# A change to a kernel

A Trainium2 kernel in raw Bass. Each change is traced through the code before it is run; then its result is given, and at the end why.

## The inputs

From the reference program:

~~~python
kernel_name = 'mk_macaron_d2_jaxref_r8_5c5668'
~~~

The reference program's inputs, by name, type and shape:

~~~text
L0_attn_x: float32 [4, 512, 128]
L0_attn_W_q: float32 [1024, 128]
L0_attn_W_k: float32 [1024, 128]
L0_attn_W_v: float32 [1024, 128]
L0_attn_W_o: float32 [128, 1024]
L0_ffn_Wg: float32 [128, 8]
L0_ffn_bg: float32 [8]
L0_ffn_W1: float32 [8, 128, 512]
L0_ffn_b1: float32 [8, 512]
L0_ffn_W2: float32 [8, 512, 128]
L0_ffn_b2: float32 [8, 128]
L1_attn_W_Q: float32 [128, 128]
L1_attn_W_K: float32 [128, 128]
L1_attn_W_V: float32 [128, 128]
L1_attn_W_K_prime: float32 [128, 128]
L1_attn_W_O: float32 [128, 128]
L1_attn_alpha: float32 []
L1_ffn_Wqkv: float32 [6, 128, 3072]
L1_ffn_q_scale: float32 [6, 64]
L1_ffn_k_scale: float32 [6, 64]
L1_ffn_Wo: float32 [6, 1024, 128]
L1_ffn_ln_g: float32 [6, 128]
L1_ffn_ln_b: float32 [6, 128]
L1_ffn_W1: float32 [6, 128, 682]
L1_ffn_b1: float32 [6, 682]
L1_ffn_W2: float32 [6, 341, 128]
L1_ffn_b2: float32 [6, 128]
~~~

## The kernel

This version passes the check below. Parts that the changes do not touch are left out, as marked.

~~~python
from contextlib import ExitStack
import numpy as np
import concourse.bass as bass
from concourse import mybir
ALU = mybir.AluOpType
ACT = mybir.ActivationFunctionType
AX_X = mybir.AxisListType.X
F32 = mybir.dt.float32
BF16 = mybir.dt.bfloat16
P = 128
D = 128
SEQS, T = 4, 512
TILES = T // P
NTOK = SEQS * T
LN_EPS = 1e-5
EXPERTS, HID = 8, 512
# ... lines 17 to 23 left out
FF = int(D * 4 * 2 / 3)
FBLK = -(-FF // P)
# ... lines 26 to 42 left out
def inverse_sqrt(dve, step, done, src, x, y, t, op, guard):
# ... lines 44 to 46 left out
    dve.tensor_scalar(y.bitcast(i32), x.bitcast(i32), -0.5, float(0x5F3759DF), ALU.mult, ALU.add).then_inc(step, 1)
    for k in range(3):
# ... lines 49 to 53 left out
        dve.scalar_tensor_tensor(out=y, in0=t, scalar=1.5, in1=y, op0=ALU.add, op1=ALU.mult).then_inc(step, 1)
# ... lines 55 to 62 left out
def layernorm_block(nc, M, src, dst, name, shifted=None):
    with ExitStack() as ctx:
        sem = stage_semaphores(nc, ctx, name)
        sb = lambda n, s: ctx.enter_context(nc.sbuf_tensor(f"{name}_{n}", s, F32))
        mean_full, centred, squared, var_full, step, rstd_full, out_ready, opened = (
            sem(n) for n in ("mean_full", "centred", "squared", "var_full", "step", "rstd_full", "out_ready", "opened"))
        sq = sb("sq", [P, 2, T])
        var, rstd, tmp = (sb(n, [P, SEQS, TILES]) for n in ("var", "rstd", "tmp"))
# ... lines 71 to 73 left out
        def _(pe):
            def spread(s):
                pe.wait_ge(step, NEWTON * (s + 1))
                if s >= 2:
                    pe.wait_ge(out_ready, s - 1)
                for i in range(TILES):
                    mm = pe.matmul(RSTD[s % 2][:, i * P:(i + 1) * P], rstd[:, s, i:i + 1].broadcast_to([P, P]),
                                   M.ident[:, :], start=True, stop=True)
                mm.then_inc(rstd_full, 1)
            for s in range(SEQS):
                if s >= 2:
                    pe.wait_ge(centred, s - 1)
                pe.matmul(MEAN[s % 2][:, :], M.mean_w[:, :], src[:, s * T:(s + 1) * T],
                          start=True, stop=True).then_inc(mean_full, 1)
            for s in range(SEQS):
# ... lines 89 to 91 left out
                for i in range(TILES):
                    mm = pe.matmul(VAR[s % 2][:, i:i + 1], sq[:, s % 2, i * P:(i + 1) * P], M.mean_w[:, 0:1],
                                   start=True, stop=True)
                mm.then_inc(var_full, 1)
                if s >= 1:
                    spread(s - 1)
            spread(SEQS - 1)
        if shifted is not None:
# ... lines 100 to 104 left out
        def _(act):
            for s in range(SEQS):
                act.wait_ge(centred, s + 1)
# ... lines 108 to 111 left out
        def _(dve):
            def scale(s):
                dve.wait_ge(rstd_full, s + 1)
                if shifted is None:
# ... lines 116 to 121 left out
            for s in range(SEQS):
                dve.wait_ge(mean_full, s + 1)
                dve.tensor_tensor(dst[:, s * T:(s + 1) * T], src[:, s * T:(s + 1) * T], MEAN[s % 2][:, :],
                                  ALU.subtract).then_inc(centred, 1)
            if shifted is not None:
                dve.wait_ge(opened, 2)
            for s in range(SEQS):
                dve.wait_ge(var_full, s + 1)
                inverse_sqrt(dve, step, NEWTON * s, VAR[s % 2][:, 0:TILES], var[:, s, :], rstd[:, s, :], tmp[:, s, :],
                             ALU.add, LN_EPS)
# ... lines 132 to 134 left out
def expert_block(nc, M, W, name, layers):
# ... lines 136 to 140 left out
    with ExitStack() as ctx:
# ... lines 142 to 163 left out
        prob, gate = (sb(n, [EXPERTS, NTOK]) for n in ("prob", "gate"))
        gates = nc.dram_tensor(f"{name}_gates", (EXPERTS, NTOK), F32).ap()
        spread = sb("spread", [P, 2, NTOK])
# ... lines 167 to 178 left out
        def _(sp):
# ... lines 180 to 184 left out
            def load_spread(e, s):
                sp.dma_start(spread[:, e % 2, seq(s)], gates[e:e + 1, seq(s)].broadcast_to([P, T])) \
# ... lines 187 to 190 left out
            for s in range(SEQS):
                sp.wait_ge(gate_ready, s + 1)
                sp.dma_start(gates[:, seq(s)], gate[:, seq(s)]).then_inc(gate_stored[s], 16)
# ... lines 194 to 207 left out
        def _(pe):
# ... lines 209 to 234 left out
            for s in range(SEQS):
                pe.wait_ge(gate_ready, s + 1)
                pe.matmul(ACC[s], M.b2[:, :], gate[:, seq(s)], start=True, stop=False, skip_group_check=True)
# ... lines 238 to 269 left out
        def _(pool):
# ... lines 271 to 295 left out
            for i in range(UNITS):
                if i % OF_EXPERT == 5 and i // OF_EXPERT + 1 < EXPERTS:
                    rest_of_weights(i // OF_EXPERT + 1)
                if chunk_at(i) is not None:
# ... lines 300 to 306 left out
        def _(dve):
# ... lines 308 to 330 left out
            for s in range(SEQS):
                dve.wait_ge(logits_full, s + 1)
                dve.wait_ge(prob_ready, s + 1)
                dve.scalar_tensor_tensor(out=gate[:, seq(s)], in0=ACC[s][0:EXPERTS, :], scalar=minus_bg[:, :],
                                         in1=prob[:, seq(s)], op0=ALU.is_gt, op1=ALU.mult).then_inc(gate_ready, 1)
            for i in range(UNITS):
# ... lines 337 to 340 left out
                dve.tensor_tensor(hid[:, i % HELD, :], hid[:, i % HELD, :], spread[:, e % 2, seq(s)],
# ... lines 342 to 344 left out
                if chunk_at(i) is not None:
                    cut_chunk(chunk_at(i))
            for s in range(SEQS):
                dve.wait_ge(second_done, UNITS - (SEQS - 1 - s) * HBLK)
                dve.scalar_tensor_tensor(out=M.x[:, seq(s)], in0=ACC[s], scalar=0.5, in1=M.x[:, seq(s)],
                                         op0=ALU.mult, op1=ALU.add).then_inc(x_updated, 1)
def linear_attention_block(nc, M):
    with ExitStack() as ctx:
        sem = stage_semaphores(nc, ctx, "lin")
# ... lines 354 to 427 left out
        def _(dve):
# ... lines 429 to 439 left out
            for s in range(SEQS):
                dve.wait_ge(out_full, s + 1)
                dve.tensor_tensor(M.x[:, s * T:(s + 1) * T], M.x[:, s * T:(s + 1) * T], B[s][:, :],
                                  ALU.add).then_inc(x_updated, 1)
def local_transformer_block(nc, M, W, name):
# ... lines 445 to 447 left out
    with ExitStack() as ctx:
# ... lines 449 to 456 left out
        q_rotated, z_attn, max_ready, e_ready, k_rotated, p_summed, recip_ready, p_ready = (
            sem(n) for n in ("q_rotated", "z_attn", "max_ready", "e_ready", "k_rotated", "p_summed", "recip_ready", "p_ready"))
# ... lines 459 to 466 left out
        centred, var_ready, xn_scaled, hid_ready, z_ffn = (
            sem(n) for n in ("centred", "var_ready", "xn_scaled", "hid_ready", "z_ffn"))
# ... lines 469 to 484 left out
        w2 = sb("w2", [P, FBLK * D])
        vec = sb("vec", [P, 2 * FBLK + 3])
# ... lines 487 to 500 left out
        xc, sqf, xn = sb("xc", [P, T]), sb("sqf", [P, T]), sb("xn", [P, T])
        var, rstd, vt = (sb(n, [P, TILES]) for n in ("var", "rstd", "vt"))
        gg = sb("gg", [P, FBLK, T])
        block = ctx.enter_context(nc.Block())
        pair = lambda b: M.psum[:, b:b + 2, :].rearrange("p a n -> p (a n)")
        WB, XB, YB, FB, ZB = 0, 2, 4, 6, 7
# ... lines 507 to 511 left out
        def upto(L, t, m=1):
            return L * (TS * m) + (t + 1 + CREDIT) * m
        def upto_seq(L, s, m=1):
            return L * (SEQS * m) + (s + 1 + CREDIT) * m
# ... lines 516 to 518 left out
        def lasts(t):
            return t % TILES == TILES - 1
        @block.sync
        def _(sp):
# ... lines 523 to 526 left out
            def load_wo(L):
                sp.dma_start(wo[:, :, :], W["wo"][ds(L, 1), :, :].rearrange("o p (q d) -> p (o q) d", d=D)
                             ).then_inc(wo_loaded, 16)
            def load_w1(L):
                sp.dma_start(w1[:, :], W["w1"][ds(L, 1), :, :].rearrange("o p n -> p (o n)")).then_inc(w1_loaded, 16)
            def load_w2(L):
                sp.dma_start(w2[:, :], W["w2"][ds(L, 1), :, :].rearrange("o p n -> p (o n)")).then_inc(w2_loaded, 16)
            def load_vec(L, a, b, loaded):
                sp.dma_start(vec[:, a:b], W["vec"][ds(L, 1), :, a:b].rearrange("o p n -> p (o n)")).then_inc(loaded, 16)
            def load_values(L, t):
                i, b = t % TILES, (L * TS + t) % KEPT
                sp.wait_ge(v_ready, upto(L, t))
                for c in range(2):
                    r = 64 * c
                    for w in range(1, TILES):
                        sp.dma_start(V2[r:r + 64, b, w, :], V[32 * (w - 1):32 * (w + 1), b, c, :]).then_inc(v2_loaded[i], 16)
                    sp.dma_start(V2[r + 32:r + 64, b, 0, :], V[0:32, b, c, :]).then_inc(v2_loaded[i], 16)
                    if i > 0:
                        sp.dma_start(V2[r:r + 32, b, 0, :], V[96:P, (b - 1) % KEPT, c, :]).then_inc(v2_loaded[i], 16)
            def refill(L, n):
                if n == 2:
# ... lines 548 to 562 stand in the diff
                    sp.wait_ge(ffn_full, upto_seq(L, -1))
                    sp.sem_inc(sp_passed, 1)
                    load_w2(L)
                    sp.wait_ge(z_ffn, upto_seq(L, -1))
                    sp.sem_inc(sp_passed, 1)
                    load_vec(L, 0, FBLK + 1, lin_bias_loaded)
            def step(L, n, live, later):
                load_values(L, n)
                if later:
                    refill(L, n)
                if n == 1 and live(n):
                    sp.wait_ge(tables_ready, L * 4 + 4)
                    sp.sem_inc(sp_passed, 1)
                    load_scales(L + 1)
            load_scales(0)
            load_wo(0)
            load_vec(0, 2 * FBLK + 1, 2 * FBLK + 3, norm_loaded)
            load_vec(0, FBLK + 1, 2 * FBLK + 1, gate_bias_loaded)
            load_w1(0)
            load_w2(0)
            load_vec(0, 0, FBLK + 1, lin_bias_loaded)
# ... lines 584 to 594 left out
        def _(pe):
# ... lines 596 to 673 left out
            def values(L, t, follows):
                i, b = t % TILES, (L * TS + t) % KEPT
                if follows:
                    pe.wait_ge(q_rotated, upto(L, t + 2))
                else:
                    pe.wait_ge(outT_ready, upto(L, t - 1))
                pe.wait_ge(v2_loaded[i], v2_count(L, t))
                pe.wait_ge(pt_ready, upto(L, t))
                pe.sem_inc(pe_passed, 1)
                for m in range(PAIRS // 2):
                    for w in range(TILES):
                        for j in range(2):
                            for c in range(2):
                                r, q, p = 64 * c, 32 * w, 2 * m + j
                                mm = pe.matmul(M.bank[WB + c][64 * j:64 * j + 64, m * P + q:m * P + q + 32],
                                               V2[r:r + 64, b, w, p * 64:(p + 1) * 64], PT[r:r + 64, p, q:q + 32],
                                               start=True, stop=True, skip_group_check=True)
                mm.then_inc(pv_full, 1)
            def output(L, t):
                i, s = t % TILES, t // TILES
                if t == 0:
# ... lines 695 to 718 stand in the diff
                pe.wait_ge(rstd_ready, upto_seq(L, s))
                pe.wait_ge(hid_ready, upto_seq(L, s - 1, FBLK))
                for i in range(TILES):
                    mm = pe.matmul(M.bank[FB][:, i * P:(i + 1) * P], rstd[:, i:i + 1].broadcast_to([P, P]), M.ident[:, :],
                                   start=True, stop=True)
                mm.then_inc(spread_full, 1)
            def gate(L, t, k):
                s = t // TILES
                if k == 0:
                    if t == TILES - 1:
                        pe.wait_ge(w1_loaded, L * 16 + 16)
                    pe.wait_ge(xn_ready, upto_seq(L, s))
                else:
                    pe.wait_ge(gelu_done, upto_seq(L, s, FBLK) - (FBLK - k))
                pe.matmul(M.bank[FB][0:blk(k), :], w1[:, FF + k * P:FF + k * P + blk(k)], xn[:, :],
                          start=True, stop=True).then_inc(gate_full, 1)
            def lin(L, t, k, newest):
                s = t // TILES
                if k == 0:
# ... lines 738 to 743 stand in the diff
                pe.matmul(M.bank[bank][0:blk(k), :], w1[:, k * P:k * P + blk(k)], xn[:, :],
                          start=True, stop=True).then_inc(lin_full, 1)
# ... lines 746 to 791 stand in the diff
                    scores(L, n - 1)
            pe.wait_ge(cleared, 3)
            for n in range(TS):
                step(0, n, lambda t: t >= 0)
# ... lines 796 to 802 stand in the diff
            for one in (qT_ready, kT_ready, q_squared, k_squared, exp_done, v_ready, pt_ready, outT_ready, xc_squared, xn_ready):
                act.sem_inc(one, CREDIT)
            act.sem_inc(gelu_done, CREDIT * FBLK)
            def round_tokens(L, s):
                act.wait_ge(z_cut, L * SEQS + s + 1)
                if L * SEQS + s >= 2:
                    act.wait_ge(q_full, upto(L, (s - 1) * TILES - 1))
                act.activation(z_hi[:, s % 2, :], z_bits[:, :], ACT.Copy).then_inc(z_high, 1)
            def square_q(L, t):
                act.wait_ge(q_full, upto(L, t))
                act.wait_ge(k_totalled, upto(L, t))
                act.activation(sq[:, :], W_, ACT.Square).then_inc(q_squared, 1)
            def square_k(L, t):
                act.wait_ge(k_full, upto(L, t))
                act.wait_ge(q_totalled, upto(L, t - 1))
                act.activation(sq[:, :], X_, ACT.Square).then_inc(k_squared, 1)
            def copy_v(L, t):
                act.wait_ge(v_full, upto(L, t))
                before = t - 2 if t >= 2 else t - 2 + TS
                if L or t >= 2:
                    act.wait_ge(v2_loaded[before % TILES], v2_count(L if t >= 2 else L - 1, before))
# ... lines 824 to 835 left out
            def exponential(L, t):
                act.wait_ge(e_ready, upto(L, t))
                flat = prob[:, :, :, :].rearrange("p q c k -> p (q c k)")
                act.activation(flat, flat, ACT.Exp).then_inc(exp_done, 1)
            def copy_probs(L, t):
                act.wait_ge(pt_full, upto(L, t))
                act.activation(PT[:, :, :].rearrange("p q n -> p (q n)"), X_, ACT.Copy).then_inc(pt_ready, 1)
            def square_centred(L, t):
                act.wait_ge(centred, upto_seq(L, t // TILES))
                act.activation(sqf[:, :], xc[:, :], ACT.Square).then_inc(xc_squared, 1)
            def affine(L, t):
                if t == TILES - 1:
                    act.wait_ge(norm_loaded, L * 16 + 16)
                act.wait_ge(xn_scaled, upto_seq(L, t // TILES))
                act.activation(xn[:, :], xn[:, :], ACT.Identity, scale=vec[:, 2 * FBLK + 1:2 * FBLK + 2],
                               bias=vec[:, 2 * FBLK + 2:2 * FBLK + 3]).then_inc(xn_ready, 1)
            def gelu(L, t, k):
                if k == 0 and t == TILES - 1:
                    act.wait_ge(gate_bias_loaded, L * 16 + 16)
                act.wait_ge(gate_full, upto_seq(L, t // TILES, FBLK) - (FBLK - 1 - k))
                act.activation(gg[0:blk(k), k, :], M.bank[FB][0:blk(k), :], ACT.Gelu,
                               bias=vec[0:blk(k), FBLK + 1 + k:FBLK + 2 + k]).then_inc(gelu_done, 1)
# ... lines 858 to 882 stand in the diff
                if n % TILES == 1 and L < DEPTH:
                    after, s = divmod(n // TILES + 1, SEQS)
                    if L + after < DEPTH:
                        round_tokens(L + after, s)
            round_tokens(0, 0)
            for n in range(TS):
                step(0, n, lambda t: t >= 0)
# ... lines 890 to 896 stand in the diff
            for one in (tq_full, tk_full, q_full, k_full, v_full, y_full, s_full, pt_full, pv_full, q_ready, k_ready,
                        mean_full, var_full, spread_full, ffn_full, rstd_ready):
                pool.sem_inc(one, CREDIT)
            pool.sem_inc(gate_full, CREDIT * FBLK)
            pool.sem_inc(lin_full, CREDIT * FBLK)
            def load_parts(L, k, loaded):
                pool.dma_start(w_hl[:, k, :, :], M.parted[L, :, k, :, :]).then_inc(loaded, 16)
            load_parts(0, 1, wk_loaded)
            load_parts(0, 2, wv_loaded)
            load_parts(0, 0, wq_loaded)
            pool.memset(kT[:, :, 0:WINDOW], 0.0).then_inc(cleared, 1)
            pool.memset(V2[:, :, 0, :], 0.0).then_inc(cleared, 1)
            pool.memset(minus_half[:, :], -0.5).then_inc(cleared, 1)
            pool.wait_ge(cleared, 3)
            def root(L, t):
                step = L * (TS * 9) + t * 9
                pool.wait_ge(guess_ready, upto(L, t))
                pool.tensor_tensor(rt[:, :], rn[:, :], rn[:, :], ALU.mult).then_inc(root_step, 1)
                pool.wait_ge(root_step, step + 1)
                pool.tensor_tensor(rt[:, :], rt[:, :], ssq[:, :], ALU.mult).then_inc(root_step, 1)
                pool.wait_ge(root_step, step + 2)
                pool.sem_inc(pool_passed, 1)
                pool.tensor_scalar(ru[:, :], rt[:, :], 0.375, -1.25, ALU.mult, ALU.add).then_inc(root_step, 1)
# ... lines 920 to 923 left out
                pool.tensor_scalar(ru[:, :], ru[:, :], 1.875, None, ALU.add).then_inc(root_step, 1)
# ... lines 925 to 932 left out
                pool.tensor_scalar(rt[:, :], rt[:, :], -0.5, 1.5, ALU.mult, ALU.add).then_inc(root_step, 1)
                pool.wait_ge(root_step, step + 9)
                pool.tensor_tensor(rn[:, :], rn[:, :], rt[:, :], ALU.mult).then_inc(root_ready, 1)
            def total_of(L, t, rotated, rc, rs, added):
                pool.wait_ge(rotated, upto(L, t))
                pool.tensor_tensor(rc[:, :], rc[:, :], rs[:, :], ALU.add).then_inc(added, 1)
# ... lines 939 to 941 left out
                pool.wait_ge(turned, upto(L, t - 1))
                pool.tensor_tensor(pair_major(out[:, :, :, :]), by_pair(rc[:, :]), spread_heads(rn[:, a:a + HEADS], DH),
                                   ALU.mult).then_inc(ready, 1)
            def rest_of_tokens(L, s):
                pool.wait_ge(z_cut, L * SEQS + s + 1)
                if L * SEQS + s >= 2:
                    pool.wait_ge(q_full, upto(L, (s - 1) * TILES - 1))
                pool.tensor_tensor(z_lo[:, s % 2, :], zs[:, s, 0:T], z_bits[:, :], ALU.subtract).then_inc(z_split, 1)
            def deviation(L, t):
                s = t // TILES
                step = L * (SEQS * 4) + s * 4
                pool.wait_ge(var_ready, upto_seq(L, s))
                pool.tensor_tensor(rstd[:, :], var[:, :], minus_half[:, 0:TILES], ALU.pow).then_inc(rstd_step, 1)
                pool.wait_ge(rstd_step, step + 1)
                pool.tensor_tensor(vt[:, :], rstd[:, :], rstd[:, :], ALU.mult).then_inc(rstd_step, 1)
                pool.wait_ge(rstd_step, step + 2)
                pool.tensor_tensor(vt[:, :], vt[:, :], var[:, :], ALU.mult).then_inc(rstd_step, 1)
                pool.wait_ge(rstd_step, step + 3)
                pool.sem_inc(pool_passed, 1)
                pool.tensor_scalar(vt[:, :], vt[:, :], -0.5, 1.5, ALU.mult, ALU.add).then_inc(rstd_step, 1)
# ... lines 962 to 969 stand in the diff
                if live(n - 1):
                    root(L, n - 1)
                if n == TS - 1 and L + 1 < DEPTH:
                    pool.wait_ge(k_full, upto(L, n))
                    load_parts(L + 1, 1, wk_loaded)
                if live(n - 1):
                    scaled(L, n - 1, k_added, tk_full, rc_k, HEADS, qk_k, k_ready)
                    total_of(L, n - 1, q_rotated, rc_q, rs_q, q_added)
                    scaled(L, n - 1, q_added, tq_full, rc_q, 0, qk_q, q_ready)
                if n == TS - 1 and L + 1 < DEPTH:
                    pool.wait_ge(v_full, upto(L, n))
                    load_parts(L + 1, 2, wv_loaded)
                if live(n):
                    total_of(L, n, k_rotated, rc_k, rs_k, k_added)
                if n % TILES == 2 and L < DEPTH:
# ... lines 985 to 990 stand in the diff
            for L in range(1, DEPTH):
                for n in range(TS):
                    step(L, n, lambda t: True)
            for n in range(5):
                step(DEPTH, n, lambda t: t < 0)
        @block.vector
        def _(dve):
            for one in (q_rotated, z_attn, max_ready, e_ready, k_rotated, p_summed, recip_ready, p_ready, q_totalled, k_totalled,
                        floor_ready, guess_ready, centred, var_ready, xn_scaled, z_ffn):
                dve.sem_inc(one, CREDIT)
            dve.sem_inc(hid_ready, CREDIT * FBLK)
            def factors(L):
                dve.wait_ge(scales_loaded, L * 16 + 16)
                for a in range(4):
                    dve.tensor_tensor(rot[:, a, :, :], M.tables[:, a, :, :],
                                      scales[:, a, :].rearrange("p (o d) -> p o d", o=1).broadcast_to([P, TILES, DH]),
                                      ALU.mult).then_inc(tables_ready, 1)
                dve.wait_ge(tables_ready, L * 4 + 4)
            def cut_tokens(L, s):
                dve.wait_ge(z_ffn, upto_seq(L, s - SEQS))
# ... lines 1011 to 1021 left out
            def total_squares(L, t, a, totalled):
                dve.tensor_reduce(ssq[:, a:a + HEADS], heads(sq[:, :]), AX_X, ALU.add).then_inc(totalled, 1)
# ... lines 1024 to 1027 left out
            def guess(L, t):
                dve.wait_ge(floor_ready, upto(L, t))
                dve.tensor_scalar(rn[:, :].bitcast(I32), ssq[:, :].bitcast(I32), -0.5, float(0x5F3759DF), ALU.mult,
                                  ALU.add).then_inc(guess_ready, 1)
# ... lines 1032 to 1041 left out
            def subtract(L, t):
                dve.wait_ge(max_ready, upto(L, t))
                dve.tensor_tensor(pair_major(prob[:, :, :, :]), by_pair(Y_), spread_heads(negmax[:, :], 2 * WINDOW),
                                  ALU.add).then_inc(e_ready, 1)
            def sum_probs(L, t):
                dve.wait_ge(exp_done, upto(L, t))
                dve.tensor_reduce(total[:, :].rearrange("p (c q) -> p c q", c=2), pair_major(prob[:, :, :, :]), AX_X,
                                  ALU.add).then_inc(p_summed, 1)
            def invert(L, t):
                dve.wait_ge(p_summed, upto(L, t))
                dve.reciprocal(recip[:, :], total[:, :]).then_inc(recip_ready, 1)
            def normalise(L, t):
                dve.wait_ge(recip_ready, upto(L, t))
                both = pair_major(prob[:, :, :, :])
                dve.tensor_tensor(both, both, spread_heads(recip[:, :], 2 * WINDOW), ALU.mult).then_inc(p_ready, 1)
            def add_attention(L, t):
                s, i = t // TILES % SEQS, t % TILES
                dve.wait_ge(y_full, upto(L, t))
                dve.tensor_tensor(zs[0:64, s, i * P:(i + 1) * P], zs[0:64, s, i * P:(i + 1) * P],
                                  M.bank[ZB][0:64, 0:P], ALU.add)
                dve.tensor_tensor(zs[64:P, s, i * P + 1:(i + 1) * P + 1], zs[64:P, s, i * P + 1:(i + 1) * P + 1],
                                  M.bank[ZB][64:P, 0:P], ALU.add).then_inc(z_attn, 1)
            def centre(L, t):
                s = t // TILES
                dve.wait_ge(mean_full, upto_seq(L, s))
# ... lines 1067 to 1073 stand in the diff
            def hidden(L, t, k):
                if k == 0 and t == TILES - 1:
                    dve.wait_ge(lin_bias_loaded, L * 16 + 16)
                dve.wait_ge(lin_full, upto_seq(L, t // TILES, FBLK) - (FBLK - 1 - k))
                bank = FB if k == 2 else ZB
                dve.scalar_tensor_tensor(out=gg[0:blk(k), k, :], in0=M.bank[bank][0:blk(k), :], scalar=vec[0:blk(k), k:k + 1],
                                         in1=gg[0:blk(k), k, :], op0=ALU.add, op1=ALU.mult).then_inc(hid_ready, 1)
            def add_ffn(L, t):
                s = t // TILES
                r = s % SEQS
                dve.wait_ge(ffn_full, upto_seq(L, s))
                dve.scalar_tensor_tensor(out=zs[0:64, r, 0:T], in0=M.bank[ZB][0:64, :],
                                         scalar=vec[0:64, FBLK:FBLK + 1], in1=zs[0:64, r, 0:T],
                                         op0=ALU.add, op1=ALU.add)
                dve.scalar_tensor_tensor(out=zs[64:P, r, 1:T + 1], in0=M.bank[ZB][64:P, :],
# ... lines 1089 to 1122 stand in the diff
                    maximum(L, n - 1)
                    subtract(L, n - 1)
                if n % TILES == 0 and L < DEPTH:
# ... lines 1126 to 1142 stand in the diff
            dve.scalar_tensor_tensor(out=x_out[0:64], in0=zs[0:64, :, 0:T], scalar=0.5, in1=x_out[0:64],
                                     op0=ALU.mult, op1=ALU.add)
            dve.scalar_tensor_tensor(out=x_out[64:P], in0=zs[64:P, :, 1:T + 1], scalar=0.5, in1=x_out[64:P],
                                     op0=ALU.mult, op1=ALU.add).then_inc(x_added, 1)
def full_attention_block(nc, M, W):
    GROUPS = 4 * SEQS
    SLOTS = 16
    CUT, TURN, LATER, VALUES, SUMS, BACK, OUT = 16, 18, 20, 23, 39, 43, 46
    PROJECT = -14
    FIRST, LAST = PROJECT - 2, SLOTS * GROUPS + OUT - SLOTS + 1
    SETS, KEPT = 4, 4
    HI, SELECTED, SIGNS, SUM_ROW = 3 * AD, 0, 2, 4
    with ExitStack() as ctx:
        sem = stage_semaphores(nc, ctx, "full")
        sb = lambda n, s, d=F32: ctx.enter_context(nc.sbuf_tensor(f"full_{n}", s, d))
        a_full, a_free, b_full, b_free = (sem(n) for n in ("a_full", "a_free", "b_full", "b_free"))
        values_done, values_out, mixed_ready, prepared = (
            sem(n) for n in ("values_done", "values_out", "mixed_ready", "prepared"))
        folded, parted, split_ready, low_cut, low_ready, widened, cut = (
            sem(n) for n in ("folded", "parted", "split_ready", "low_cut", "low_ready", "widened", "cut"))
        coefs = sb("coefs", [P, 2])
# ... lines 1164 to 1190 left out
        def value_step(K):
            u, k = at(K, VALUES)
            return (u, k // 8, k % 8 // 2) if u is not None and k % 2 == 0 else (None, None, None)
        a_nth, b_nth = {}, {}
        for K in range(FIRST, LAST + 1):
            u, k = at(K, 0)
            if u is not None:
                a_nth["max", u, k] = len(a_nth)
            for name, offset in (("turn", TURN), ("sums", SUMS), ("back", BACK), ("out", OUT)):
                if begins(K, offset) is not None:
                    a_nth[name, begins(K, offset)] = len(a_nth)
            u, k = at(K, LATER)
            if u is not None:
# ... lines 1204 to 1206 left out
            if u is not None and u % 4 == 0:
                b_nth["v", u // 4] = len(b_nth)
            for y in range(3):
                if begins(K, PROJECT + 2 * y) is not None:
# ... lines 1211 to 1222 left out
        def _(pe):
# ... lines 1224 to 1235 left out
            for K in range(FIRST, LAST + 1):
                u, k = at(K, 0)
                u2, j = at(K, LATER)
                if u2 is not None and j == 0:
                    pe.wait_ge(a_free, a_nth["turn", u2] + 1)
                if u is not None:
# ... lines 1242 to 1245 left out
                for e in range(2):
                    if u is not None:
# ... lines 1248 to 1252 left out
                    if u2 is not None:
# ... lines 1254 to 1259 left out
                if u is not None and u % 4 == 0:
# ... lines 1261 to 1266 left out
                for y in range(3):
                    u = begins(K, PROJECT + 2 * y)
                    if u is not None:
# ... lines 1270 to 1274 left out
                if u is not None:
# ... lines 1276 to 1286 left out
                if u is not None:
# ... lines 1288 to 1293 left out
                if u is not None:
# ... lines 1295 to 1301 left out
                if u is not None:
# ... lines 1303 to 1309 left out
                if u is not None:
# ... lines 1311 to 1314 left out
        def _(act):
            act.wait_ge(M.full_loaded, 16 * M.full_dmas)
            act.wait_ge(prepared, 6)
            for K in range(FIRST, LAST + 1):
                u, j = at(K, LATER)
                if u is not None:
# ... lines 1321 to 1328 left out
                if u is not None and u % 4 == 0:
# ... lines 1330 to 1333 left out
                for y in range(3):
                    u = begins(K, PROJECT + 2 * y)
                    if u is not None:
# ... lines 1337 to 1347 left out
                if u is not None and kb == TILES - 1:
# ... lines 1349 to 1353 left out
        def _(pool):
            pool.memset(lowest[:, :, :, :], 0.0).then_inc(prepared, 1)
            for K in range(FIRST, LAST + 1):
                for y in range(3):
                    u = begins(K, PROJECT + 2 * y)
                    if u is not None:
# ... lines 1360 to 1366 left out
                        pool.tensor_tensor(qkk[:, u % KEPT, y, :], high[:, m % 2, :], rest[:, m % 2, :],
                                           ALU.add).then_inc(split_ready, 1)
                u = begins(K, SUMS)
                if u is not None:
# ... lines 1371 to 1375 left out
                if u is not None:
                    pool.wait_ge(a_free, a_nth["back", u] + 1)
                    pool.tensor_tensor(mixed[:, :], part[:, 0, :], part[:, 1, :], ALU.add).then_inc(mixed_ready, 1)
        @block.vector
        def _(dve):
# ... lines 1381 to 1383 left out
            dve.tensor_scalar(other[:, :], M.sel[:, SUM_ROW:SUM_ROW + 1], -1.0, 1.0, ALU.mult, ALU.add)
            dve.tensor_scalar(coefs[:, 1:2], M.alpha[:, :], -1.0, 1.0, ALU.mult, ALU.add)
# ... lines 1386 to 1389 left out
            dve.tensor_tensor(coefs[:, :], coefs[:, :], M.sel[:, SUM_ROW:SUM_ROW + 1].broadcast_to([P, 2]), ALU.add).then_inc(prepared, 1)
# ... lines 1391 to 1397 left out
            for K in range(FIRST, LAST + 1):
                u, k = at(K, 0)
                if u is not None:
# ... lines 1401 to 1405 left out
                for y in range(3):
                    u = begins(K, PROJECT + 2 * y + 1)
                    if u is not None:
# ... lines 1409 to 1415 left out
                if u is not None:
# ... lines 1417 to 1425 left out
                if u is not None:
                    n = a_nth["turn", u]
                    dve.wait_ge(a_full, n + 1)
                    dve.tensor_tensor(shifted[:, u % 2, :], qkk[:, u % KEPT, 0, :], B[A_PAIRS[n % 2][0]], ALU.add).then_inc(a_free, 1)
                u = begins(K, SUMS)
                if u is not None:
# ... lines 1432 to 1437 left out
                if u is not None:
# ... lines 1439 to 1445 left out
                if u is not None:
                    n, s = a_nth["out", u], u // 4
                    dve.wait_ge(a_full, n + 1)
                    dve.tensor_tensor(M.x[:, s * T:(s + 1) * T], M.x[:, s * T:(s + 1) * T], B[A_PAIRS[n % 2][0]],
                                      ALU.add).then_inc(a_free, 1)
def program(nc, A, out):
    M = Shared()
    with ExitStack() as ctx:
        sb = lambda n, s, d=F32: ctx.enter_context(nc.sbuf_tensor(n, s, d))
        sem = lambda n: ctx.enter_context(nc.semaphore(n))
        M.psum = ctx.enter_context(nc.psum_tensor("psum", [P, 8, 512], F32))
        M.bank = [M.psum[:, b, :] for b in range(8)]
        M.x = sb("x", [P, NTOK])
        M.zs = sb("zs", [P, SEQS, T + 2])
        M.ident = sb("ident", [P, P])
        M.ident16 = sb("ident16", [P, P], BF16)
        M.mean_w = sb("mean_w", [P, P])
        M.tables = sb("tables", [P, 4, TILES, DH])
        mask32 = sb("mask32", [P, 2, 2 * WINDOW])
        M.mask = sb("mask", [P, 2, 2 * WINDOW], BF16)
        M.sel = sb("sel", [P, 5])
        M.alpha = sb("alpha", [P, 1])
        M.parted = nc.dram_tensor("parted", (DEPTH, P, 3, 2, INNER), F32).ap()
        x_loaded, const_loaded, consts = sem("x_loaded"), sem("const_loaded"), sem("consts")
        M.moe_loaded, M.lin_loaded, M.full_loaded, stored = (
            sem("moe_loaded"), sem("lin_loaded"), sem("full_loaded"), sem("stored"))
        early = ctx.enter_context(ExitStack())
        M.xh = early.enter_context(nc.sbuf_tensor("xh_early", [P, NTOK], F32))
        with ExitStack() as moe:
# ... lines 1475 to 1484 left out
            with nc.Block() as block:
# ... lines 1486 to 1500 left out
                def _(dve):
                    dve.memset(M.mean_w[:, :], 1.0 / D).then_inc(consts, 1)
# ... lines 1503 to 1554 left out
def layout(I):
    c = np.ascontiguousarray
    I = {k: np.asarray(v) for k, v in I.items()}
    pairs = lambda w: c(w.reshape(LIN_HEADS // 2, P, D).transpose(1, 0, 2).reshape(P, -1))
    L1 = "L1_ffn_"
    b1, vecs = I[L1 + "b1"], np.zeros((DEPTH, P, 2 * FBLK + 3), np.float32)
    w2 = np.zeros((DEPTH, P, FBLK, D), np.float32)
    for k in range(FBLK):
        n = blk(k)
        vecs[:, :n, k] = b1[:, k * P:k * P + n]
        vecs[:, :n, FBLK + 1 + k] = b1[:, FF + k * P:FF + k * P + n]
        w2[:, :n, k] = I[L1 + "W2"][:, k * P:k * P + n]
    for j, n in ((FBLK, "b2"), (2 * FBLK + 1, "ln_g"), (2 * FBLK + 2, "ln_b")):
# ... lines 1568 to 1604 left out
~~~

## The check

Each version is built for the chip and then run in the instruction-level simulator with its race detector on. The run must end, and the outputs must be finite and agree with the reference within bounds. A version can fail by a data race, a semaphore race, a deadlock, NaN or inf, wrong values, a read of memory that it has not written, or a refusal by the build. The simulator fills memory that was never written with NaN and refuses most reads of bytes that still belong to an earlier tile. The race detector takes semaphore waits and drains, with what follows from them, as order. Queue order serves between TensorE's matmuls and transposes, except in the row-tile case below; on another engine it does not order a compute instruction's write after an earlier compute instruction's read, whatever the distance. It also counts as data races, when nothing orders them, two engines on one PSUM bank and 32-partition quadrant, reads included; two matmuls from different row tiles of one tiling mode into one bank and quadrant; and two Pool instructions in which different Q7 cores both read or both write the same 16 partitions, the cores being counted from each operand's start partition. A wait on an engine's compute instruction covers its earlier compute instructions. Most reads of SBUF or PSUM bytes last written under another tensor's name are refused, padding included.

## Change 1, to the kernel above

~~~diff
--- before.py
+++ after.py
@@ -548,15 +548,15 @@
                     sp.wait_ge(y_full, upto(L, -1))
                     sp.sem_inc(sp_passed, 1)
                     load_wo(L)
-                if n == 4:
+                if n == 5:
                     sp.wait_ge(xn_ready, upto_seq(L, -1))
                     sp.sem_inc(sp_passed, 1)
                     load_vec(L, 2 * FBLK + 1, 2 * FBLK + 3, norm_loaded)
-                if n == 6:
+                if n == 7:
                     sp.wait_ge(gelu_done, upto_seq(L, -1, FBLK))
                     sp.sem_inc(sp_passed, 1)
                     load_vec(L, FBLK + 1, 2 * FBLK + 1, gate_bias_loaded)
-                if n == 7:
+                if n == 8:
                     sp.wait_ge(lin_full, upto_seq(L, -1, FBLK))
                     sp.sem_inc(sp_passed, 1)
                     load_w1(L)
@@ -695,24 +695,27 @@
                     pe.wait_ge(wo_loaded, L * 16 + 16)
                 pe.wait_ge(outT_ready, upto(L, t))
                 if i == 0:
-                    pe.wait_ge(var_ready, upto_seq(L, s - 1))
+                    pe.wait_ge(centred, upto_seq(L, s - 1))
                 elif i == 1:
                     pe.wait_ge(z_ffn, upto_seq(L, s - 2))
                 elif i == 2:
                     pe.wait_ge(z_attn, upto(L, t - 1))
                 else:
-                    pe.wait_ge(hid_ready, upto_seq(L, s - 1, FBLK) - 1)
+                    pe.wait_ge(hid_ready, upto_seq(L, s - 1, FBLK) - 2)
                 for p in range(PAIRS):
                     mm = pe.matmul(M.bank[ZB][:, 0:P], wo[:, p, :], outT[:, p // (PAIRS // 2), p % (PAIRS // 2), :],
                                    start=(p == 0), stop=(p == PAIRS - 1))
                 mm.then_inc(y_full, 1)
             def mean(L, t):
                 pe.wait_ge(z_attn, upto(L, t))
+                pe.wait_ge(hid_ready, upto_seq(L, t // TILES - 1, FBLK) - 1)
                 pe.matmul(M.bank[ZB], M.mean_w[:, :], zs[:, t // TILES % SEQS, 0:T], start=True, stop=True).then_inc(mean_full, 1)
-            def variance(L, t):
+            def variance(L, t, newest):
                 pe.wait_ge(xc_squared, upto_seq(L, t // TILES))
+                pe.wait_ge(z_attn, upto(L, newest))
                 for i in range(TILES):
-                    mm = pe.matmul(M.bank[ZB][:, i:i + 1], sqf[:, i * P:(i + 1) * P], M.mean_w[:, 0:1], start=True, stop=True)
+                    mm = pe.matmul(M.bank[ZB][:, i * P:(i + 1) * P], sqf[:, i * P:(i + 1) * P], M.mean_w[:, :],
+                                   start=True, stop=True)
                 mm.then_inc(var_full, 1)
             def spread(L, t):
                 s = t // TILES
@@ -738,6 +741,7 @@
                     pe.wait_ge(z_attn, upto(L, newest))
                 elif k == 1:
                     pe.wait_ge(hid_ready, upto_seq(L, s, FBLK) - 2)
+                    pe.wait_ge(z_attn, upto(L, newest))
                 else:
                     pe.wait_ge(gelu_done, upto_seq(L, s, FBLK))
                 bank = FB if k == 2 else ZB
@@ -746,46 +750,47 @@
             def last_matmul(L, t, newest):
                 if t == TILES - 1:
                     pe.wait_ge(w2_loaded, L * 16 + 16)
-                pe.wait_ge(z_attn, upto(L, newest))
+                if newest is not None:
+                    pe.wait_ge(var_ready, upto_seq(L, newest // TILES))
                 pe.wait_ge(hid_ready, upto_seq(L, t // TILES, FBLK))
                 for k in range(FBLK):
                     mm = pe.matmul(M.bank[ZB], w2[0:blk(k), k * D:(k + 1) * D], gg[0:blk(k), k, :],
                                    start=(k == 0), stop=(k == FBLK - 1))
                 mm.then_inc(ffn_full, 1)
             def step(L, n, live):
+                newest = n - 4 if live(n - 4) else -1
                 if live(n):
                     project_k(L, n, live(n - 3))
+                if live(n - 4):
+                    output(L, n - 4)
                 if live(n - 3):
                     values(L, n - 3, live(n - 1))
-                if live(n - 5) and lasts(n - 5):
-                    spread(L, n - 5)
                 if live(n - 6) and lasts(n - 6):
-                    gate(L, n - 6, 1)
-                if live(n - 4) and lasts(n - 4):
-                    variance(L, n - 4)
+                    spread(L, n - 6)
                 if live(n - 7) and lasts(n - 7):
-                    lin(L, n - 7, 1, None)
+                    gate(L, n - 7, 1)
                 if live(n):
                     project_v(L, n, live(n - 2))
-                if live(n - 3):
-                    output(L, n - 3)
-                if live(n):
                     project_q(L, n, live(n - 3))
+                if live(n - 5) and lasts(n - 5):
+                    variance(L, n - 5, newest)
+                if live(n - 8) and lasts(n - 8):
+                    lin(L, n - 8, 1, newest)
                 if live(n - 1):
                     turn_k(L, n - 1, live(n))
                     turn_q(L, n - 1, live(n))
+                if live(n - 7) and lasts(n - 7):
+                    lin(L, n - 7, 0, newest)
                 if live(n - 6) and lasts(n - 6):
-                    lin(L, n - 6, 0, n - 3 if live(n - 3) else -1)
-                if live(n - 5) and lasts(n - 5):
-                    gate(L, n - 5, 0)
+                    gate(L, n - 6, 0)
+                if live(n - 8) and lasts(n - 8):
+                    lin(L, n - 8, 2, newest)
+                if live(n - 9) and lasts(n - 9):
+                    last_matmul(L, n - 9, n - 5 if live(n - 5) else None)
                 if live(n - 7) and lasts(n - 7):
-                    lin(L, n - 7, 2, None)
-                if live(n - 8) and lasts(n - 8):
-                    last_matmul(L, n - 8, n - 3 if live(n - 3) else -1)
-                if live(n - 6) and lasts(n - 6):
-                    gate(L, n - 6, 2)
-                if live(n - 3) and lasts(n - 3):
-                    mean(L, n - 3)
+                    gate(L, n - 7, 2)
+                if live(n - 4) and lasts(n - 4):
+                    mean(L, n - 4)
                 if live(n - 2):
                     turn_probs(L, n - 2, live(n - 1))
                 if live(n - 1):
@@ -796,7 +801,7 @@
             for L in range(1, DEPTH):
                 for n in range(TS):
                     step(L, n, lambda t: True)
-            for n in range(8):
+            for n in range(9):
                 step(DEPTH, n, lambda t: t < 0)
         @block.scalar
         def _(act):
@@ -858,25 +863,25 @@
             def step(L, n, live):
                 if live(n - 3):
                     copy_probs(L, n - 3)
-                if live(n - 4) and lasts(n - 4):
-                    square_centred(L, n - 4)
-                if live(n - 6) and lasts(n - 6):
-                    gelu(L, n - 6, 0)
+                if live(n - 5) and lasts(n - 5):
+                    square_centred(L, n - 5)
+                if live(n - 7) and lasts(n - 7):
+                    gelu(L, n - 7, 0)
                 if live(n):
                     square_k(L, n)
+                if live(n - 2):
+                    exponential(L, n - 2)
                 if live(n - 3):
                     copy_out(L, n - 3)
-                if live(n - 2):
-                    exponential(L, n - 2)
-                if live(n - 5) and lasts(n - 5):
-                    affine(L, n - 5)
-                if live(n - 6) and lasts(n - 6):
-                    gelu(L, n - 6, 1)
                 if live(n - 7) and lasts(n - 7):
-                    gelu(L, n - 7, 2)
+                    gelu(L, n - 7, 1)
+                if live(n - 8) and lasts(n - 8):
+                    gelu(L, n - 8, 2)
                 if live(n):
                     copy_v(L, n)
                     square_q(L, n)
+                if live(n - 6) and lasts(n - 6):
+                    affine(L, n - 6)
                 if live(n - 1):
                     copy_k(L, n - 1)
                     copy_q(L, n - 1)
@@ -890,7 +895,7 @@
             for L in range(1, DEPTH):
                 for n in range(TS):
                     step(L, n, lambda t: True)
-            for n in range(8):
+            for n in range(9):
                 step(DEPTH, n, lambda t: t < 0)
         @block.gpsimd
         def _(pool):
@@ -962,8 +967,6 @@
                 pool.wait_ge(rstd_step, step + 4)
                 pool.tensor_tensor(rstd[:, :], rstd[:, :], vt[:, :], ALU.mult).then_inc(rstd_ready, 1)
             def step(L, n, live):
-                if live(n - 5) and lasts(n - 5):
-                    deviation(L, n - 5)
                 if n == 0 and 0 < L < DEPTH:
                     pool.wait_ge(q_full, upto(L, -1))
                     load_parts(L, 0, wq_loaded)
@@ -985,6 +988,8 @@
                     after, s = divmod(n // TILES + 1, SEQS)
                     if L + after < DEPTH:
                         rest_of_tokens(L + after, s)
+                if live(n - 5) and lasts(n - 5):
+                    deviation(L, n - 5)
             rest_of_tokens(0, 0)
             for n in range(TS):
                 step(0, n, lambda t: t >= 0)
@@ -1067,7 +1072,7 @@
                 dve.tensor_tensor(xc[:, :], zs[:, s % SEQS, 0:T], M.bank[ZB], ALU.subtract).then_inc(centred, 1)
             def take_variance(L, t):
                 dve.wait_ge(var_full, upto_seq(L, t // TILES))
-                dve.tensor_scalar(var[:, :], M.bank[ZB][:, 0:TILES], LN_EPS, None, ALU.add).then_inc(var_ready, 1)
+                dve.tensor_scalar(var[:, :], M.bank[ZB].rearrange("p (i n) -> p i n", n=P)[:, :, 0], LN_EPS, None, ALU.add).then_inc(var_ready, 1)
             def rescale(L, t):
                 dve.wait_ge(spread_full, upto_seq(L, t // TILES))
                 dve.tensor_tensor(xn[:, :], xc[:, :], M.bank[FB], ALU.mult).then_inc(xn_scaled, 1)
@@ -1089,34 +1094,38 @@
                                          scalar=vec[64:P, FBLK:FBLK + 1], in1=zs[64:P, r, 1:T + 1],
                                          op0=ALU.add, op1=ALU.add).then_inc(z_ffn, 1)
             def step(L, n, live):
-                if live(n - 4) and lasts(n - 4):
-                    take_variance(L, n - 4)
                 if live(n):
                     if n == 0:
                         factors(L)
                     by_cosine(L, n, 2, k_squared, X_, rc_k, k_ready)
                     total_squares(L, n, HEADS, k_totalled)
                     by_sine(L, n, 3, X_, rs_k, k_rotated)
-                if live(n - 8) and lasts(n - 8):
-                    hidden(L, n - 8, 2)
-                if live(n - 3):
-                    add_attention(L, n - 3)
+                if live(n - 9) and lasts(n - 9):
+                    hidden(L, n - 9, 2)
+                if live(n - 4):
+                    add_attention(L, n - 4)
+                if live(n - 6) and lasts(n - 6):
+                    rescale(L, n - 6)
                 if live(n - 2):
                     sum_probs(L, n - 2)
                     invert(L, n - 2)
                     normalise(L, n - 2)
+                if live(n - 5) and lasts(n - 5):
+                    take_variance(L, n - 5)
+                if live(n - 8) and lasts(n - 8):
+                    hidden(L, n - 8, 1)
                 if live(n):
                     by_cosine(L, n, 0, q_squared, W_, rc_q, q_ready)
                     total_squares(L, n, 0, q_totalled)
-                if live(n - 6) and lasts(n - 6):
-                    hidden(L, n - 6, 0)
-                if live(n - 3) and lasts(n - 3):
-                    centre(L, n - 3)
+                if live(n - 7) and lasts(n - 7):
+                    hidden(L, n - 7, 0)
+                if live(n - 4) and lasts(n - 4):
+                    centre(L, n - 4)
                 if live(n):
                     floored(L, n)
                     guess(L, n)
-                if live(n - 8) and lasts(n - 8):
-                    add_ffn(L, n - 8)
+                if live(n - 9) and lasts(n - 9):
+                    add_ffn(L, n - 9)
                 if live(n):
                     by_sine(L, n, 1, W_, rs_q, q_rotated)
                 if live(n - 1):
@@ -1126,17 +1135,13 @@
                     after, s = divmod(n // TILES + 1, SEQS)
                     if L + after < DEPTH:
                         cut_tokens(L + after, s)
-                if live(n - 4) and lasts(n - 4):
-                    rescale(L, n - 4)
-                if live(n - 6) and lasts(n - 6):
-                    hidden(L, n - 6, 1)
             cut_tokens(0, 0)
             for n in range(TS):
                 step(0, n, lambda t: t >= 0)
             for L in range(1, DEPTH):
                 for n in range(TS):
                     step(L, n, lambda t: True)
-            for n in range(8):
+            for n in range(9):
                 step(DEPTH, n, lambda t: t < 0)
             dve.wait_ge(z_ffn, upto_seq(DEPTH, -1))
             x_out = M.x[:, :].rearrange("p (s n) -> p s n", n=T)
~~~

### Trace

**Step 1. Inventory.**
- SP `refill`: the norm, gate-bias and w1 reloads move from n = 4, 6, 7 to 5, 7, 8. The ffn and w2 tail follows `load_w1` in that block.
- PE `output`: the i = 0 guard changes from `var_ready` to `centred`, and the i = 3 guard from `hid_ready - 1` to `- 2`. Bank ZB = 7.
- PE `mean` gains a `hid_ready` wait. `variance` gains `newest` and writes all of ZB.
- `lin` k = 1 gains a `z_attn` wait. `last_matmul` trades `z_attn` for a conditional `var_ready`.
- PE `step`: `output` moves to n-4 ahead of `values`, and the feed-forward stages move one step later.
- ACT and DVE `step`: same shift and reordering. Pool: `deviation` goes to the end of its step.
- `take_variance` reads column 0 of each 128-column block. PE, ACT and DVE drains grow from 8 to 9 trips.

**Step 2. Do the SP reloads close a cycle?** For the previous layer's last tile t = -1: `affine` runs at n = 5, `gelu` 2 at n = 7, `lin` 2 at n = 7, `last_matmul` and `add_ffn` at n = 8. The moved SP waits sit at n = 5, 7, 8, 8, 8. First new uses for t = 3 are `affine` and `gate` 0 at n = 9, `gelu` 0 and `hidden` 0 at n = 10, `last_matmul` at n = 12. Each of these reloads waits only on its own or an earlier step, and each use comes later. No cycle.

**Step 3. Do drains and token cuts still fit?** `range(9)` reaches n = 8, where n-9 = -1 and `lasts(-1)` holds, so the last sequence finishes. `cut_tokens` for the next layer's s = 0 stands at n = 12 and needs `z_ffn` of s = 0, t = 3. `add_ffn` runs at n = 12, earlier in the same DVE step. For s = 3 it is n = 24, which is n = 8 of the next layer, where the cut of s = 3 stands. Closed.

**Step 4. New operands.** `M.bank[ZB].rearrange("p (i n) -> p i n", n=P)[:, :, 0]` gives 4 fp32 values at step 128, matching `var` [P, 4]. DVE may read PSUM so. The four matmuls write 128 columns each inside one 2 KiB bank, each with `start=True`; a later one clears bits, not data, and nothing accumulates. Values are unchanged: every column of `mean_w` holds 1/D.

**Step 5. Order of ZB users in PE order, by n % 4.**
- 0: `output` i=0, `variance(n-5)`, `last_matmul(n-9)`.
- 1: `output` i=1.
- 2: `output` i=2, `lin` 0.
- 3: `output` i=3, `lin` 1, `mean(n-4)`.

DVE reads ZB in the same order, but where in the step matters. In DVE step n, `add_attention(n-4)` precedes `sum_probs`, `invert` and `normalise(n-2)`; `take_variance(n-5)` follows them.

**Step 6. Steady guards.** `output` i=0 waits `centred` of s-1, covering `mean`. `variance` waits `z_attn` of n-4. `last_matmul` waits `var_ready` of n-5. `output` i=1, t = 4s+1, waits `z_ffn` of s-2; at n-1 = 4s+4 `last_matmul` handled 4s-5, which is sequence s-2. `output` i=2 and `lin` 0 wait `z_attn`. `output` i=3 waits the first `hid_ready` of its group. `lin` 1 waits `z_attn`, and `mean` the second `hid_ready`. All match, provided each listed stage is live.

**Step 7. First trip, L = 0, s = 0, i = 1.** `output(1)` is at n = 5; its `z_ffn` wait is met by the initial `CREDIT`. What covers `add_attention(0)` of DVE step 4? PE's `turn_probs(2)` at step 4 consumes `normalise(2)`, which sits after `add_attention(0)` on DVE. The body of `turn_probs` is left out, but its input is what `normalise` wrote. This trip appears ordered.

**Step 8. Second trip, L = 0, s = 1.** At n = 8 PE issues `output(4)` and `variance(3)`. `last_matmul` would need `live(-1)`, false under `t >= 0`, so its new wait `pe.wait_ge(var_ready, upto_seq(L, newest // TILES))` does not run. The next ZB writer is `output(5)` at n = 9, i = 1:

`pe.wait_ge(z_ffn, upto_seq(L, s - 2))`

Its value is upto_seq(0, -1) = 0 + (-1 + 1 + CREDIT) = CREDIT. DVE supplied exactly that with `dve.sem_inc(one, CREDIT)` at the start, so it holds nothing back. Is `take_variance(3)`, reading ZB in DVE step 8, covered some other way?

**Step 9. Other routes to that read.**
- `outT_ready` of t = 5 comes from `copy_out` in ACT step 8, fed by `values(5)`. Its `q_rotated` wait is for t = 7, DVE step 7. Too early.
- `turn_probs(6)` in PE step 8 needs `normalise(6)`, which stands before `take_variance(3)` in DVE step 8. The cover that saved step 7 stops one instruction short.
- `q_rotated` of t = 8 does come after the read on DVE, and `values(6)` at n = 9 waits for it, but the diff puts `output` ahead of `values`.
- `exponential(7)` waits `e_ready` of t = 7, later on DVE, but in ACT step 9 it stands after `copy_probs(6)`; it feeds no input of `output(5)`.
- Pool's `deviation(3)` waits `var_ready`, but at the end of Pool step 8. Its next products for PE serve `spread(3)` and `turn_k(8)` in step 9, after `output(5)`.
- `project_k(9)` precedes `output(5)` and its body is left out. A `q_rotated` wait on t = 8 there would make the printed one in `values` redundant, so the printed lines point against it.

**Step 10. Consequence.** `take_variance(3)` reads bank 7 on all partitions while `output(5)` may write columns 0 to 127 of it from TensorE, with no semaphore path between. Column 0 is among the read words. The Trainium skill's PSUM page says two engines on one bank and quadrant at once raise a collision, and hardware does not arbitrate. Before the change, `output` i=0 waited `var_ready` of s-1, which closed this pair; the removed line has no replacement until `last_matmul` becomes live at n = 12.

**Step 11. Remaining places.** FB: `spread` waits all three `hid_ready`, `gate` 0 waits `xn_ready`, which follows `rescale`; later gates and `lin` 2 wait `gelu_done`. In the drain, `lin` 0 at n = 6 follows `add_ffn` of n = 4 through `rescale` and `xn_ready`. `last_matmul` at n = 8 has `newest` None, and its `hid_ready` wait covers `lin` 1. These hold. Pool's `deviation` at the end of step n feeds `spread` at n+1, so no deadlock.

**Step 12. Weighing.** One gap stands: layer 0, second sequence, `take_variance(3)` against `output(5)`. The detector judges by order, not timing, so a data race on ZB is expected. Doubt remains over waits in the lines left out, such as those of `project_k` and the turns.

Verdict before the run: it fails with a data race (chance of passing: 14 in 100).

### Result

The version failed with a data race.

~~~text
PsumBankConflict: PSUM bank conflict (core 0): PE WRITE(psum) and the earlier DVE READ(psum) both use PSUM bank 7, partitions 0-31, and nothing orders them: the earlier instruction is DVE instruction #666 and engine PE is only synchronized with DVE instructions through #665.
Prior Instruction I-31855 : DVE TensorScalarPtr wait:S[loc0_var_full]>=5 out=[dt.float32@loc0_var_set:[[4, 128], [1, 4]]] in=[dt.float32@psum_set+3584:[[4096, 128], [128, 4]], 0.00001] op0=AluOpType.add reverse0=False op1=AluOpType.bypass reverse1=False apply_transpose=False is_tensor_scalar_addr=False is_scalar_tensor_tensor=False is_tensor_tensor_scan=False negate_second_output=False  update:S[loc0_var_ready]++1
Current Instruction I-7273 :  PE Matmult wait:S[loc0_z_ffn]>=4 out=[dt.float32@psum_set+3584:[[4096, 128], [1, 128]]] in=[dt.float32@loc0_outT_set:[[1024, 128], [1, 128]], dt.float32@loc0_wo_set:[[1024, 128], [1, 128]]] start_tensor_calc=True stop_tensor_calc=False tile_size=(128, 128) tile_position=(0, 0) 
~~~

## Trying a fix

Steps 8 to 10 found this. The DVE read #666, waiting `loc0_var_full` >= 5, is `take_variance(3)`; the PE write, waiting `loc0_z_ffn` >= 4, is `output(5)`, held only by CREDIT. The i = 1 branch must also wait `var_ready` of sequence s-1.

~~~diff
--- before.py
+++ after.py
@@ -698,4 +698,5 @@
                     pe.wait_ge(centred, upto_seq(L, s - 1))
                 elif i == 1:
+                    pe.wait_ge(var_ready, upto_seq(L, s - 1))
                     pe.wait_ge(z_ffn, upto_seq(L, s - 2))
                 elif i == 2:
~~~

For `output(5)` the new value is 5, reached only when `take_variance(3)` ends, so bank 7 is free. That read waits for `variance(3)`, already issued by PE at n = 8, and stands on DVE right behind `normalise(6)`, which `turn_probs(6)` in PE step 8 has already waited for, so no cycle arises. For the first sequence the credit meets the wait; from n = 13 the `z_ffn` wait already implies it. The risk is a later fault in layers 1 and up or the drain, which the stopped run did not reach. Chance of passing: 85 in 100.

The patched version passed the check.

The run confirms that the added wait closes the conflict and that no later fault shows in layers 1 and up or in the drain; the patched version was not run on a chip. The patch cures the fault and keeps the whole change. "held only by CREDIT" passes over the `outT_ready` wait in `output`, which step 9 found too early to cover the read.

## Why change 1 failed

The rule is the check's: two engines on one PSUM bank and 32-partition quadrant must be ordered, reads included. Before the change, the i = 0 guard `pe.wait_ge(var_ready, upto_seq(L, s - 1))` held the next `output` until the variance read was done.

The result on a chip could be wrong: the Trainium skill's PSUM page says that colliding readers mostly get wrong data. How often the two would overlap in time is not known.

The trace in hindsight. Steps 8 and 9 decided it, down to the tiles and the cover that "stops one instruction short". The bodies of `project_k` and the turns were left out; the failing run settles that none of them ordered this pair. The closures in steps 2, 3, 6 and 11 agree with the patched version, which adds only the one wait and passes. The "same shift" that step 1 gives for DVE is not exact: `rescale` goes from n - 4 to n - 6 and `hidden` with k = 1 from n - 6 to n - 8, two steps each; the verdict does not rest on it.

To carry over. When stages of a software pipeline are shifted and a bank guard moves onto a later stage, check the first trips where that stage is not yet live and the remaining wait is met by initial semaphore credit.
